# A change to a kernel

A Trainium2 kernel in raw Bass. Each change is traced through the code before it is run; then its result is given, and at the end why.

## The inputs

From the reference program:

~~~python
kernel_name = 'mk_recurrent_d2_jaxref_r8_ea5fa5'
~~~

The reference program's inputs, by name, type and shape:

~~~text
L0_attn_x: float32 [2, 512, 512]
L0_ffn_gate_w: float32 [512, 8]
L0_ffn_up_w: float32 [512, 1024]
L0_ffn_down_w: float32 [1024, 512]
L0_ffn_fc1_w: float32 [512, 256]
L0_ffn_fc2_w: float32 [256, 512]
L0_ffn_expert_w: float32 [256, 256]
L0_ffn_ln_gamma: float32 [512]
L0_ffn_ln_beta: float32 [512]
L1_attn_norm_w: float32 [512]
L1_attn_in_proj_w: float32 [18560, 512]
L1_attn_conv_w: float32 [10240, 4]
L1_attn_conv_b: float32 [10240]
L1_attn_dt_bias: float32 [128]
L1_attn_A_log: float32 [128]
L1_attn_Dp: float32 [128]
L1_attn_gnorm_w: float32 [8192]
L1_attn_out_proj_w: float32 [512, 8192]
L1_ffn_gate_q: int32 [1792, 512]
L1_ffn_gate_s: float32 [1792, 4]
L1_ffn_up_q: int32 [1792, 512]
L1_ffn_up_s: float32 [1792, 4]
L1_ffn_down_q: int32 [512, 1792]
L1_ffn_down_s: float32 [512, 14]
~~~

## The kernel

This version passes the check below. Parts that the changes do not touch are left out, as marked.

~~~python
from contextlib import ExitStack
import concourse.bass as bass
from concourse import mybir
F32 = mybir.dt.float32
U32 = mybir.dt.uint32
I32 = mybir.dt.int32
F32R = mybir.dt.float32r
ALU = mybir.AluOpType
ACT = mybir.ActivationFunctionType
P = 128
T = 1024
NT = T // P
D = 512
KD = D // P
NB = 2
SEQ = T // NB
TB = SEQ // P
TOPK = 6
EPS = 1e-5
UP = 1024
KU = UP // P
LAT = 256
KL = LAT // P
NE = 8
HEADS = 128
HP = 64
GROUPS = 8
NST = 128
HG = HEADS // GROUPS
CG = HG * HP
KC = CG // P
DI = HEADS * HP
CONV = 4
INT = 1792
KI = INT // P
GU = 2 * KD * P
TURN_STEP = 6
GROUP_N = 3 * NT * HG + 4 * HG
class Sems:
    def __init__(self, nc, ctx):
        self.nc, self.ctx = nc, ctx
    def __call__(self, name):
        return self.ctx.enter_context(self.nc.semaphore(name))
def chain_on(eng, sem):
    n = [0]
    def link(ins):
        n[0] += 1
        ins.then_inc(sem, 1)
        eng.wait_ge(sem, n[0])
    return link
def three_passes(nc, dst, l_hi, l_lo, r_hi, r_lo, start, stop):
    nc.tensor.matmul(dst, l_hi, r_hi, start=start, stop=False)
    nc.tensor.matmul(dst, l_hi, r_lo, start=False, stop=False)
    return nc.tensor.matmul(dst, l_lo, r_hi, start=False, stop=stop)
def layer0(nc, a, x1, x1_mv, ident, x1_dram, x1_stored, table):
    with ExitStack() as ctx:
        sem = Sems(nc, ctx)
        def sb(name, shape, dt=F32):
            return ctx.enter_context(nc.sbuf_tensor(name, shape, dt))
# ... lines 60 to 102 left out
        ps_a = ctx.enter_context(nc.psum_tensor("ps_a", [P, 4, 512], F32))
        ps_d = ctx.enter_context(nc.psum_tensor("ps_d", [P, 4, 512], F32))
# ... lines 105 to 135 left out
        A_N, D_N = 2 * KD + KU + 2 * KL, 3 * TB
        def a_dft(n, m): return NT + A_N * n + m
        def a_up(n, m): return NT + A_N * n + KD + m
        def a_lat(n, m): return NT + A_N * n + KD + KU + m
        def a_exo(n, m): return NT + A_N * n + KD + KU + KL + m
        def a_rout(n, t): return NT + A_N * n + KD + KU + 2 * KL + t
        def d_corr(n, t): return D_N * n + t
        def d_log(n, t): return D_N * n + TB + t
        def d_shared(n, t): return D_N * n + 2 * TB + t
# ... lines 145 to 173 left out
            def turn(eng_sem, i, base=4):
                if i >= base:
                    pe.wait_ge(eng_sem, i - base + 1)
# ... lines 177 to 253 left out
        def up_hi(act, k):
            nc.scalar.activation(upw_hi[:, k, :], upw[:, k, :], ACT.Copy).then_inc(up_hi_ready, 1)
# ... lines 256 to 319 left out
        def _(dve):
            link = chain_on(dve, dve_chain)
            def xn_rest(t):
                c = slice(t * P, (t + 1) * P)
                dve.wait_ge(act_took, t + 1)
                nc.vector.tensor_tensor(xnT_lo[:, :, c], ps_a[:, t % 4, :].rearrange("p (k c) -> p k c", k=KD),
                                        xnT_hi[:, :, c].bitcast(F32), ALU.subtract).then_inc(xn_lo_ready, 1)
            for t in range(NT):
                dve.wait_ge(x_loaded[t], 16)
                link(nc.vector.bn_stats(stats[:, t, :], x1[:, t, :]))
                link(nc.vector.bn_aggr(mv[:, t, :], stats[:, t, :]))
                nc.vector.tensor_scalar(mv[:, t, 1:2], mv[:, t, 1:2], EPS, None, ALU.add).then_inc(var_ready, 1)
            dve.wait_ge(std_ready, 1)
            link(nc.vector.reciprocal(rstd[:], std[:]))
# ... lines 334 to 430 left out
def layer1_inputs(nc, a, xn, mv, x1_stored, ident, ones, h_hi, h_lo, group_dram, acs_dram, g_dram):
    with ExitStack() as ctx:
        sem = Sems(nc, ctx)
        def sb(name, shape, dt=F32):
            return ctx.enter_context(nc.sbuf_tensor(name, shape, dt))
# ... lines 436 to 469 left out
        ps = ctx.enter_context(nc.psum_tensor("m_ps", [P, 8, 512], F32))
# ... lines 471 to 515 left out
        def g_store(sp, j):
            sp.wait_ge(g_ready, j + 1)
            sp.dma_start(g_dram[:, j, :], g[:, j % 4, :]).then_inc(g_stored[j % 4], 16)
        def pe_gate_up(pe, m):
            pe.wait_ge(gu_lo_ready, m + 1)
            for n in range(NB):
                if m:
                    pe.wait_ge(inner_ready[n], m)
                for part in range(2):
                    for k in range(KD):
                        at = slice((part * KD + k) * P, (part * KD + k + 1) * P)
                        c = slice(n * SEQ, (n + 1) * SEQ)
                        mm = three_passes(nc, ps[:, 2 * n + part, :], gu_hi[:, m % 2, at], gu_lo[:, m % 2, at],
                                          xn_hi[:, k, c], xn_lo[:, k, c], k == 0, k == KD - 1)
                mm.then_inc(gate_up_done[n], 1)
        def pe_down(pe, i):
# ... lines 532 to 543 left out
            mm.then_inc(down_done, 1)
        def pe_turn(src, first):
            for t in range(NT):
                mm = nc.tensor.transpose(ps[:, first + t // 4, (t % 4) * P:(t % 4 + 1) * P],
                                         src[:, t * P:(t + 1) * P], ident[:])
            mm.then_inc(turned, 1)
        def act_gate_up(act, m):
            act.wait_ge(gu_scaled, m + 1)
            if m >= 2:
                act.wait_ge(gate_up_done[NB - 1], m - 1)
            nc.scalar.activation(gu_hi[:, m % 2, :], gu_w[:, m % 2, :], ACT.Copy).then_inc(gu_hi_ready, 1)
        def act_down(act, i):
            act.wait_ge(d_scaled, i + 1)
            if i >= 2:
                act.wait_ge(down_done, i - 1)
            nc.scalar.activation(d_hi[:, i % 2, :], d_w[:, i % 3, :], ACT.Copy).then_inc(d_hi_ready, 1)
        def act_in(act, i):
            n = i // KI
            act.wait_ge(inner_ready[n], i % KI + 1)
            if i >= 2:
                act.wait_ge(down_done, i - 1)
            nc.scalar.activation(in_hi[:, i % 2, :], gated[:, 0, :] if n == 0 else inner1[:, i % KI, :],
                                 ACT.Copy).then_inc(in_hi_ready, 1)
        def act_out(act, j):
            act.wait_ge(down_done, KI * (j // TB + 1))
            if j >= 4:
                act.wait_ge(g_stored[j % 4], 16 * (j // 4))
            bank = j + 4 if j < TB else j - TB
            nc.scalar.activation(g[:, j % 4, :], ps[:, bank, :], ACT.Silu).then_inc(g_ready, 1)
        def act_exp(act, n):
            act.wait_ge(v_ready, n + 1)
            if n:
                act.wait_ge(acs_ready, n * TB)
            nc.scalar.activation(av, v[:, n, :], ACT.Abs).then_inc(act_chain, 1)
            act.wait_ge(act_chain, n + 1)
            nc.scalar.activation(e, av, ACT.Exp, scale=-1.0).then_inc(e_ready, 1)
        def act_decay(act, n):
            for t in range(n * TB, (n + 1) * TB):
                act.wait_ge(acs_ready, t + 1)
                last = acs[:, (t + 1) * P - 1:(t + 1) * P]
                ins = nc.scalar.activation(decay[:, t * P:(t + 1) * P], acs[:, t * P:(t + 1) * P], ACT.Exp,
                                           bias=last, scale=-1.0)
            ins.then_inc(decay_ready, 1)
            for i, t in enumerate((n * TB + 1, n * TB + 2)):
                ins = nc.scalar.activation(lastdecay[:, 2 * n + i:2 * n + i + 1],
                                           acs[:, (t + 1) * P - 1:(t + 1) * P], ACT.Exp)
            ins.then_inc(decay_ready, 1)
        def dve_log_terms(link, n):
            dve = nc.vector
            dve.wait_ge(e_ready, n + 1)
            dve.tensor_scalar(u1, e, 1.0, None, ALU.add).then_inc(u1_ready, 1)
            dve.wait_ge(u1_ready, n + 1)
            link(dve.tensor_scalar(av, u1, -1.0, None, ALU.add))
            link(dve.tensor_scalar(z, av, 0.0, None, ALU.is_equal))
            link(dve.tensor_tensor(av, av, z, ALU.add))
            link(dve.reciprocal(step, av))
            link(dve.tensor_tensor(step, step, e, ALU.mult))
            link(dve.tensor_tensor(z, z, e, ALU.mult))
# ... lines 602 to 615 left out
        def dve_decay(n):
            dve, c = nc.vector, slice(n * SEQ, (n + 1) * SEQ)
            dve.wait_ge(decay_ready, 2 * (n + 1))
            dve.tensor_tensor(decay[:, c], decay[:, c], dt[:, c], ALU.mult).then_inc(dd_ready, 1)
            for i in (2 * n, 2 * n + 1):
                dve.tensor_scalar(diag[:, i, :], ident[:], lastdecay[:, i:i + 1], None,
                                  ALU.mult).then_inc(diag_ready, 1)
        def dve_group():
            def banks(b):
                return ps[:, b:b + 2, :].rearrange("p b (t g h) -> p (b t) g h", t=4, g=GROUPS)
            def part(i):
                return group[:, :, i * NT * HG:(i + 1) * NT * HG].rearrange("p g (t h) -> p t g h", t=NT)
            dve = nc.vector
            for i, (at, bank) in enumerate(((0, 0), (2, 2), (1, 0))):
                dve.wait_ge(turned, i + 1)
                dve.tensor_copy(part(at), banks(bank)).then_inc(group_ready, 1)
            dve.wait_ge(turned, 4)
            dve.tensor_copy(group[:, :, 3 * NT * HG:].rearrange("p g (c h) -> p c g h", c=4),
                            ps[:, 2, :].rearrange("p (c g h) -> p c g h", c=4, g=GROUPS)).then_inc(group_ready, 1)
        def dve_in_lo(dve, i):
            dve.wait_ge(in_hi_ready, i + 1)
            nc.vector.tensor_tensor(in_lo[:, i % 2, :], gated[:, 0, :] if i < KI else inner1[:, i % KI, :],
                                    in_hi[:, i % 2, :].bitcast(F32), ALU.subtract).then_inc(in_lo_ready, 1)
        def dve_scale_gate_up(dve, m):
            dve.wait_ge(gu_loaded[m % 2], 32 * (m // 2 + 1))
            nc.vector.tensor_tensor(gu_w[:, m % 2, :], gu_q[:, m % 2, :], gu_w[:, m % 2, :],
                                    ALU.mult).then_inc(gu_scaled, 1)
        def dve_scale_down(dve, i):
            dve.wait_ge(d_loaded[i % 3], 32 * (i // 3 + 1))
            nc.vector.tensor_tensor(d_w[:, i % 3, :], d_q[:, i % 3, :], d_w[:, i % 3, :],
                                    ALU.mult).then_inc(d_scaled, 1)
# ... lines 647 to 669 left out
            def load_gate_up(m):
                if m >= 2:
                    sp.wait_ge(gu_lo_ready, m - 1)
                sp.dma_start(gu_q[:, m % 2, :], a["gu_q"][m]).then_inc(gu_loaded[m % 2], 16)
                sp.dma_start(gu_w[:, m % 2, :], a["gu_s"][m:m + 1, :].to_broadcast((P, GU))
                             ).then_inc(gu_loaded[m % 2], 16)
            def load_down(i):
                if i >= 3:
                    sp.wait_ge(d_lo_ready, i - 2)
                m = i % KI
                sp.dma_start(d_q[:, i % 3, :], a["d_q"][m]).then_inc(d_loaded[i % 3], 16)
                sp.dma_start(d_w[:, i % 3, :], a["d_s"][m:m + 1, :].to_broadcast((P, D))
                             ).then_inc(d_loaded[i % 3], 16)
# ... lines 683 to 810 left out
        def _(dve):
            link = chain_on(dve, dve_chain)
            nc.vector.tensor_scalar(var_eps[:], mv[:, :, 1], EPS, None, ALU.add).then_inc(var_ready, 1)
            dve.wait_ge(std_ready, 1)
            link(nc.vector.reciprocal(rstd[:], std[:]))
# ... lines 816 to 820 left out
            link(nc.vector.tensor_tensor(meansq[:], meansq[:], mv[:, :, 1], ALU.mult))
            nc.vector.tensor_scalar(meansq[:], meansq[:], EPS, None, ALU.add).then_inc(meansq_ready, 1)
            for t in range(2, NT):
                nc.vector.tensor_scalar(xn[:, t, :], xn[:, t, :], mv[:, t, 0:1], rstd[:, t:t + 1],
# ... lines 825 to 865 left out
            def rest_gate_up(m):
                pool.wait_ge(gu_hi_ready, m + 1)
                nc.gpsimd.tensor_tensor(gu_lo[:, m % 2, :], gu_w[:, m % 2, :], gu_hi[:, m % 2, :].bitcast(F32),
                                        ALU.subtract).then_inc(gu_lo_ready, 1)
            def rest_down(i):
                pool.wait_ge(d_hi_ready, i + 1)
                nc.gpsimd.tensor_tensor(d_lo[:, i % 2, :], d_w[:, i % 3, :], d_hi[:, i % 2, :].bitcast(F32),
                                        ALU.subtract).then_inc(d_lo_ready, 1)
# ... lines 874 to 889 left out
BC_SLOT = 2
LOADS = [("HG", k) for k in range(BC_SLOT)] + [("BC", 0)] + [("HG", k) for k in range(BC_SLOT, KC)]
NLOAD = len(LOADS)
CONVS = [2 + k for k in range(BC_SLOT)] + [1, 0] + [2 + k for k in range(BC_SLOT, KC)]
NCONV = len(CONVS)
C_AT, B_AT = CONVS.index(1), CONVS.index(0)
def slot_jobs(k):
    def ahead(i):
        return i // KC, i % KC
    before, after = ("Y", "X") if k < BC_SLOT else ("X", "Y")
# ... lines 900 to 908 left out
JOBS = [job for k in range(KC) for _, job in slot_jobs(k)]
ROLE = {job: role for k in range(KC) for role, job in slot_jobs(k)}
PER = {"ST": KC, "DIAG": KC, "OFF": KC, "H": NCONV, "T": KC, "G": KC, "CB": 1, "BT": 1}
BANKS = 4
def mixer(nc, a, acc, ident, ones, h_hi, h_lo, group_dram, acs_dram, x1_dram, g_dram, out):
    with ExitStack() as ctx:
        sem = Sems(nc, ctx)
        def sb(name, shape, dt=F32):
            return ctx.enter_context(nc.sbuf_tensor(name, shape, dt))
        mask = sb("s_mask", [P, P])
        par = sb("s_par", [P, 2, 66])
        steps = sb("s_steps", [P, 2, 3, TB, HG])
        cdecay = sb("s_cdecay", [P, 2, 2, HG])
        skip4 = sb("s_skip4", [P, 2, KC])
        w_raw = sb("s_w_raw", [P, 2, 2 * KD * P])
# ... lines 924 to 950 left out
        ps = ctx.enter_context(nc.psum_tensor("s_ps", [P, BANKS, 512], F32))
        ps_o = ctx.enter_context(nc.psum_tensor("s_ps_o", [P, TB, 512], F32))
# ... lines 953 to 990 left out
        class Unit:
            def __init__(self, g, b, first=False, last=False):
                self.g, self.b, self.u, self.first, self.last = g, b, 2 * g + b, first, last
                self.scans = not (isinstance(g, int) and g < 0)
            def ahead(self, n):
                if n == 1:
                    return Unit(self.g + self.b, 1 - self.b, first=not self.scans)
                return self if n == 0 else Unit(self.g - 1 + self.b, 1 - self.b)
            def at(self, per, i):
                return self.u * per + i + 1
        def exists(un, job):
            return not un.last if job[1] else un.scans
        def bank_free(pe, un, job):
            pos, owner = JOBS.index(job) - 1, un
            while True:
                if pos < 0:
                    if not owner.scans:
                        return
                    pos, owner = pos + len(JOBS), before(owner)
                if bank_of(owner, JOBS[pos]) == bank_of(un, job) and exists(owner, JOBS[pos]):
                    kind, ahead, i = JOBS[pos]
                    u = (un.u if owner is un else un.u - 1) + ahead
                    pe.wait_ge(freed[kind], u * PER[kind] + i + 1)
                    return
                pos -= 1
        def before(un):
            return Unit(-1, 1) if un.first else un.ahead(-1)
        freed = {**took, "DIAG": y_lo_ready, "H": tile_ready}
        def bank_of(un, job):
            return {"B": 0, "C": 1, "X": 2 + un.b, "Y": 3 - un.b}[ROLE[job]]
        def bank(un, job):
            return ps[:, bank_of(un, job), :]
        def load_slot(v, c):
            return (v.b + c) % 2, NLOAD * v.g + (NLOAD * v.b + c) // 2 + 1
        def loads_of(k):
            return [c for c in range(NLOAD) if LOADS[c] == ("HG", k) or k == BC_SLOT and LOADS[c][0] == "BC"]
        def loads_at_start(k):
            return loads_of(k) if k == 0 else [LOADS.index(("HG", k))] if k == BC_SLOT else []
        def loads_ahead(k):
            return [c for c in loads_of(k + 1) if c not in loads_at_start(k + 1)] if k + 1 < KC else []
        def conv_tile(v, i):
            j = CONVS[i]
            return bT[:, v.b, :] if j == 0 else cT[:, v.b, :] if j == 1 else hid[:, j - 2, :]
        def channel_tile_before(un, k):
            if not (un.scans if k == 0 else not un.last):
                return None
            i = CONVS.index(2 + (k - 1) % KC)
            return un.ahead(1 if k else 0), i, bank(un if k else before(un), ("H", 1, i))
        UNITS = NB * GROUPS
        x1_b = w_raw[:].rearrange("p b (h d) -> p (b h) d", d=D)
        g_b = w_lo[:].rearrange("p b (h d) -> p (b h) d", d=D).bitcast(F32)
        def ffn_b(t):
            return g_b[:, t % TB, :]
        def sp_back(sp, n):
            if n == 0:
                sp.wait_ge(w_lo_ready, UNITS * NLOAD)
            else:
                sp.wait_ge(out_ready, TB)
            sp.dma_start(x1_b, x1_dram[:, n * TB:(n + 1) * TB, :]).then_inc(back[n], 16)
            if n == 0:
                sp.wait_ge(tile_ready, UNITS * NCONV)
            sp.dma_start(g_b, g_dram[:, n * TB:(n + 1) * TB, :]).then_inc(back[n], 16)
        def product(eng, tensor_tensor, t):
            eng.wait_ge(op_took, (UNITS - NB + t // TB) * TB + t % TB + 1)
            eng.wait_ge(back[t // TB], 32)
            tensor_tensor(acc[:, t, :], acc[:, t, :], ffn_b(t), ALU.mult).then_inc(product_ready, 1)
        def dve_total(dve, t):
            dve.wait_ge(product_ready, t + 1)
            dve.wait_ge(back[t // TB], 32)
            nc.vector.tensor_tensor(acc[:, t, :], acc[:, t, :], x1_b[:, t % TB, :], ALU.add).then_inc(out_ready, 1)
        def sp_out(sp, tiles):
            for t in tiles:
                sp.wait_ge(out_ready, t + 1)
                sp.dma_start(out[:, t, :], acc[:, t, :]).then_inc(out_stored, 16)
        def sp_params(sp, v, wait):
            if wait is not None:
                sp.wait_ge(y_hi_ready, wait)
                sp.wait_ge(y_lo_ready, wait)
            sp.dma_start(par[:, v.b], a["par"][:, bass.ds(v.g, 1), :].rearrange("p g c -> p (g c)")
                         ).then_inc(par_loaded[v.b], 16)
            src = group_dram[:, bass.ds(v.g, 1), 0:3 * NT * HG].rearrange("p g (s t h) -> p (g s) (t h)", s=3, t=NT)
            sp.dma_start(steps[:, v.b].rearrange("p s t h -> p s (t h)"),
                         src[:, :, v.b * TB * HG:(v.b + 1) * TB * HG]).then_inc(par_loaded[v.b], 16)
            at = 3 * NT * HG + v.b * 2 * HG
            sp.dma_start(cdecay[:, v.b].rearrange("p c h -> p (c h)"),
                         group_dram[:, bass.ds(v.g, 1), at:at + 2 * HG].rearrange("p g c -> p (g c)")
                         ).then_inc(par_loaded[v.b], 16)
        def sp_load(sp, v, c, free=True):
            slot, _ = load_slot(v, c)
            if free:
                sp.wait_ge(w_lo_ready, v.u * NLOAD + c - 1)
            sp.dma_start(w_raw[:, slot, :], a["w_in"][bass.ds(v.g * NLOAD + c, 1), :, :].rearrange("o p n -> (o p) n")
                         ).then_inc(w_loaded[slot], 16)
        def sp_rows(sp, v, k, free=True):
            for h in (2 * k, 2 * k + 1):
                if free:
                    sp.wait_ge(diff_ready, v.u * HG + h - 3)
                    sp.wait_ge(scale_ready, v.u * HG + h - 3)
                sp.dma_start(rows[:, h % 4, :], acs_dram[bass.ds(v.g * HG + h, 1), v.b * SEQ:(v.b + 1) * SEQ]
                             .to_broadcast((P, SEQ))).then_inc(rows_loaded[h % 4], 16)
        def sp_unit(sp, un):
            v = un.ahead(1)
            if not un.scans:
                sp.dma_start(mask[:], a["mask"]).then_inc(mask_loaded, 16)
            for k in range(KC):
                if un.scans:
                    if not (un.first and k < 2):
                        sp.wait_ge(wo_lo_ready, un.u * KC + k - 1)
                    sp.dma_start(wo_raw[:, k % 2, :], a["w_out"][bass.ds(un.g * KC + k, 1), :, :]
                                 .rearrange("o p n -> (o p) n")).then_inc(wo_loaded[k % 2], 16)
                job = ("T", *divmod(k + 2, KC))
                if exists(un, job):
                    sp_rows(sp, un.ahead(job[1]), job[2], free=un.scans)
                if not un.last:
                    for c in loads_of(k):
                        sp_load(sp, v, c, free=un.scans or c >= 2)
                    if k == 0:
                        sp_params(sp, v, None if un.first or not un.scans else un.u * KC)
                elif k == 1:
                    sp_back(sp, 0)
        def sp_last(sp):
            sp_out(sp, range(TB))
            sp_back(sp, 1)
            sp_out(sp, range(TB, NT))
            sp.wait_ge(out_stored, 16 * NT)
        def pe_project(pe, v, c, half, dst, kind):
            slot, _ = load_slot(v, c)
            pe.wait_ge(w_hi_ready, v.at(NLOAD, c))
            pe.wait_ge(w_lo_ready, v.at(NLOAD, c))
            cols = slice(v.b * SEQ, (v.b + 1) * SEQ)
            for k in range(KD):
                at = slice((half * KD + k) * P, (half * KD + k + 1) * P)
                mm = three_passes(nc, dst, w_hi[:, slot, at], w_lo[:, slot, at], h_hi[:, k, cols], h_lo[:, k, cols],
                                  k == 0, k == KD - 1)
            mm.then_inc(done[kind], 1)
        def pe_cb(pe, v, dst):
            pe.wait_ge(tile_ready, v.at(NCONV, B_AT))
            for i in range(TB):
                c = slice(i * P, (i + 1) * P)
                mm = nc.tensor.matmul(dst[:, c], bT[:, v.b, c], cT[:, v.b, c], start=True, stop=True)
            mm.then_inc(done["CB"], 1)
        def pe_bt(pe, v, dst):
            for i in range(TB - 1):
                c = slice(i * P, (i + 1) * P)
                mm = nc.tensor.transpose(dst[:, c], bT[:, v.b, c], ident[:])
            mm.then_inc(done["BT"], 1)
        def pe_turn(pe, v, k, dst):
            pe.wait_ge(tile_ready, v.at(NCONV, CONVS.index(2 + k)))
            for i in range(TB):
                c = slice(i * P, (i + 1) * P)
                mm = nc.tensor.transpose(dst[:, c], hid[:, k, c], ident[:])
            mm.then_inc(done["T"], 1)
        def pe_state(pe, v, k, dst):
            pe.wait_ge(took["BT"], v.at(1, 0))
            pe.wait_ge(took["T"], v.at(KC, k))
            for i in range(TB - 1):
                mm = nc.tensor.matmul(dst[:, i * P:(i + 1) * P], b_l[:, v.b, i, :], hdd[:, k % 2, i, :],
                                      start=True, stop=True)
            mm.then_inc(done["ST"], 1)
        def pe_op(pe, v, k, tiles):
            if tiles[0] == 0:
                for s in (wo_hi_ready, wo_lo_ready, y_hi_ready, y_lo_ready):
                    pe.wait_ge(s, v.at(KC, k))
            for t in tiles:
                c = slice(t * P, (t + 1) * P)
                mm = three_passes(nc, ps_o[:, t, :], y_hi[:, k % 2, c], y_lo[:, k % 2, c], wo_hi[:, k % 2, :],
                                  wo_lo[:, k % 2, :], k == 0, k == KC - 1)
            if tiles[-1] == TB - 1:
                mm.then_inc(op_done, 1)
        def pe_ssq(pe, v, dst):
            pe.wait_ge(ssq_ready, v.at(KC - 1, KC - 2))
            for t in range(TB):
                mm = nc.tensor.matmul(dst[:, 3 * P + t:3 * P + t + 1], ssq[:, t * P:(t + 1) * P], ones[:, 0:1], start=True, stop=True)
            mm.then_inc(ssq_done, 1)
        def pe_diag(pe, v, k, dst):
            pe.wait_ge(m_ready, v.at(HG, 2 * k + 1))
            pe.wait_ge(took["T"], v.at(KC, k))
            for j in range(TB):
                c = slice(j * P, (j + 1) * P)
                for e in range(2):
                    mm = nc.tensor.matmul(dst[e * HP:(e + 1) * HP, c], hdt[:, k % 2, j, e * HP:(e + 1) * HP],
                                          lm[:, (2 * k + e) % 4, c], start=True, stop=True)
            mm.then_inc(done["DIAG"], 1)
        def pe_off(pe, v, k, dst):
            pe.wait_ge(took["ST"], v.at(KC, k))
            for j in range(TB - 1):
                mm = nc.tensor.matmul(dst[:, j * P:(j + 1) * P], state[:, k % 2, j, :],
                                      cT[:, v.b, (j + 1) * P:(j + 2) * P], start=True, stop=True)
            mm.then_inc(done["OFF"], 1)
        def pe_unit(pe, un):
            prev = before(un)
            for k in range(KC):
                done_pair = (un, k - 1) if k else (prev, KC - 1)
                for _, job in slot_jobs(k):
                    kind, n, i = job
                    if kind == "T" and done_pair[0].scans:
                        if done_pair[1] == 0 and not un.first:
                            pe.wait_ge(op_took, un.u * TB)
                        pe_op(pe, *done_pair, (0, 1))
                        pe_op(pe, *done_pair, (2, 3))
                    if not exists(un, job):
                        continue
                    v = un.ahead(n)
                    dst = bank(un, job)
                    bank_free(pe, un, job)
                    if kind == "CB":
                        pe_cb(pe, v, dst)
                    elif kind == "BT":
                        pe_bt(pe, v, dst)
                    elif kind == "ST":
                        if k == 0 and un.scans and not un.first:
                            pe_ssq(pe, prev, dst)
                        pe_state(pe, v, i, dst)
                    elif kind == "T":
                        pe_turn(pe, v, i, dst)
                    elif kind == "H":
                        j = CONVS[i]
                        c, half = (LOADS.index(("BC", 0)), j) if j < 2 else (LOADS.index(("HG", j - 2)), 0)
                        pe_project(pe, v, c, half, dst, "H")
                    elif kind == "G":
                        pe_project(pe, v, LOADS.index(("HG", i)), 1, dst, "G")
                    elif kind == "DIAG":
                        pe_diag(pe, v, k, dst)
                    else:
                        pe_off(pe, v, k, dst)
        def pe_last(pe):
            v = Unit(GROUPS - 1, 1)
            pe_op(pe, v, KC - 1, (0, 1))
            pe_op(pe, v, KC - 1, (2, 3))
            pe.wait_ge(took["OFF"], v.at(KC, KC - 1))
            pe_ssq(pe, v, bank(v, ("OFF", 0, KC - 1)))
        def act_w(act, v, c, first=False):
            slot, n = load_slot(v, c)
            act.wait_ge(w_loaded[slot], 16 * n)
            if not (first and c < 2):
                act_done(act, v, c - 2)
            nc.scalar.activation(w_hi[:, slot, :], w_raw[:, slot, :], ACT.Copy).then_inc(w_hi_ready, 1)
        def act_done(eng, v, c):
            u = v.u if c >= 0 else v.u - 1
            kind, k = LOADS[c % NLOAD]
            eng.wait_ge(done["H"], u * NCONV + (B_AT if kind == "BC" else CONVS.index(2 + k)) + 1)
        def act_diff(act, v, k, first=False):
            if not first:
                act.wait_ge(done["DIAG"], v.u * KC + k - 1)
            for h in (2 * k, 2 * k + 1):
                act.wait_ge(rows_loaded[h % 4], 16 * (v.u * (HG // 4) + h // 4 + 1))
                for i in range(TB):
                    c = slice(i * P, (i + 1) * P)
                    ins = nc.scalar.activation(lm[:, h % 4, c], rows[:, h % 4, c], ACT.Relu,
                                               bias=steps[:, v.b, 2, i, h:h + 1], scale=-1.0)
                ins.then_inc(diff_ready, 1)
        def act_exps(act, v, k):
            for h in (2 * k, 2 * k + 1):
                act.wait_ge(diff_ready, v.at(HG, h))
                nc.scalar.activation(lm[:, h % 4, :], lm[:, h % 4, :], ACT.Exp, scale=-1.0).then_inc(exp_ready, 1)
        def act_scale(act, v, k, first=False):
            if not first:
                act.wait_ge(took["OFF"], v.u * KC + k - 1)
            for h in (2 * k, 2 * k + 1):
                e = h % 2
                nc.scalar.activation(scale[e * HP:(e + 1) * HP, k % 2, :], rows[e * HP:(e + 1) * HP, h % 4, P:],
                                     ACT.Exp).then_inc(scale_ready, 1)
        def act_tap(act, v, i, src):
            j = CONVS[i]
            act.wait_ge(done["H"], v.at(NCONV, i))
            act.wait_ge(par_loaded[v.b], 48 * (v.g + 1))
            if not v.first or i >= 2:
                act.wait_ge(tile_ready, v.u * NCONV + i - 1)
            nc.scalar.activation(cv[:, i % 2, :], src, ACT.Identity,
                                 bias=par[:, v.b, 40 + j:41 + j],
                                 scale=par[:, v.b, 4 * j + 3:4 * j + 4]).then_inc(tap_ready, 1)
        def act_tanh(act, v, i, th):
            act.wait_ge(took["H"], v.at(NCONV, i))
            nc.scalar.activation(th, cv[:, i % 2, :], ACT.Tanh, scale=0.5).then_inc(th_ready, 1)
        def act_gate(act, v, k, src):
            act.wait_ge(done["G"], v.at(KC, k))
            if not v.first or k:
                act.wait_ge(took["G"], v.u * KC + k)
            nc.scalar.activation(tg[:], src, ACT.Tanh, scale=0.5).then_inc(tg_ready, 1)
        def act_y(act, un, k):
            act.wait_ge(y_ready, un.at(KC, k))
            if not (un.first and k < 2):
                act.wait_ge(op_done, un.u * KC + k - 1)
            nc.scalar.activation(y_hi[:, k % 2, :], bank(un, ("DIAG", 0, k)), ACT.Copy,
                                 scale=par[:, un.b, 58 + k:59 + k]).then_inc(y_hi_ready, 1)
        def act_sq(act, un, k):
            if k >= 2:
                act.wait_ge(ssq_ready, un.u * (KC - 1) + max(k - 2, 1))
            elif not un.first:
                act.wait_ge(ssq_ready, un.u * (KC - 1))
            nc.scalar.activation(sq[:, k % 2, :], bank(un, ("DIAG", 0, k)), ACT.Square).then_inc(sq_ready, 1)
        def act_wo(act, un, k):
            act.wait_ge(wo_loaded[k % 2], 16 * (un.u * (KC // 2) + k // 2 + 1))
            if not (un.first and k < 2):
                act.wait_ge(op_done, un.u * KC + k - 1)
            nc.scalar.activation(wo_hi[:, k % 2, :], wo_raw[:, k % 2, :], ACT.Copy).then_inc(wo_hi_ready, 1)
        def act_rms(act, v):
            act.wait_ge(ssq_took, v.at(1, 0))
            nc.scalar.activation(rms[:], meansq[:], ACT.Sqrt).then_inc(rms_ready, 1)
        def act_unit(act, un):
            v = un.ahead(1)
            for k in range(KC):
                tile = channel_tile_before(un, k)
                job = ("T", *divmod(k + 2, KC))
                two_on = (un.ahead(job[1]), job[2]) if exists(un, job) else None
                b_and_c = k == BC_SLOT and not un.last
                if tile:
                    act_tap(act, *tile)
                if not un.last:
                    for c in loads_at_start(k):
                        act_w(act, v, c, not un.scans)
                    if not b_and_c:
                        for c in loads_ahead(k):
                            act_w(act, v, c, not un.scans)
                if un.scans:
                    act_wo(act, un, k)
                if two_on:
                    act_diff(act, *two_on, not un.scans)
                    act_scale(act, *two_on, not un.scans)
                if tile:
                    act_tanh(act, *tile)
                if k == 0 and un.scans and not un.first:
                    act_rms(act, un.ahead(-1))
                if two_on:
                    act_exps(act, *two_on)
                if un.scans:
                    act_y(act, un, k)
                    act_sq(act, un, k)
                if b_and_c:
                    c_bank, b_bank = bank(un, ("H", 1, C_AT)), bank(un, ("H", 1, B_AT))
                    act_tap(act, v, C_AT, c_bank)
                    act_tap(act, v, B_AT, b_bank)
                    act_tanh(act, v, C_AT, c_bank)
                if not un.last:
                    act_gate(act, v, k, bank(un, ("G", 1, k)))
                if b_and_c:
                    act_tanh(act, v, B_AT, b_bank)
                    for c in loads_ahead(k):
                        act_w(act, v, c, not un.scans)
        def dve_state(dve, v, k, src, c):
            if c == 0:
                dve.wait_ge(done["ST"], v.at(KC, k))
                if k >= 2 or not v.first:
                    dve.wait_ge(done["OFF"], v.u * KC + k - 1)
                nc.vector.tensor_copy(state[:, k % 2, 0, :], src[:, 0:P]).then_inc(state_chain, 1)
                return
            dve.wait_ge(state_chain, (v.u * KC + k) * 2 + c)
            for e in range(2):
                h, cols = 2 * k + e, slice(e * HP, (e + 1) * HP)
                ins = nc.vector.scalar_tensor_tensor(
                    state[:, k % 2, c, cols], state[:, k % 2, c - 1, cols], cdecay[:, v.b, c - 1, h:h + 1],
                    src[:, c * P + e * HP:c * P + (e + 1) * HP], ALU.mult, ALU.add)
            ins.then_inc(state_chain if c == 1 else took["ST"], 1)
        def dve_turn(dve, v, k, src):
            dve.wait_ge(done["T"], v.at(KC, k))
            pair = slice(2 * k, 2 * k + 2)
            by_head = src.rearrange("p (c h e) -> p c h e", c=TB, h=2)
            nc.vector.tensor_tensor(hdd[:, k % 2].rearrange("p c (h e) -> p c h e", h=2), by_head[:, 0:TB - 1],
                                    steps[:, v.b, 1, 0:TB - 1, pair].unsqueeze(3).to_broadcast((P, TB - 1, 2, HP)),
                                    ALU.mult)
            nc.vector.tensor_tensor(hdt[:, k % 2].rearrange("p c (h e) -> p c h e", h=2), by_head,
                                    steps[:, v.b, 0, :, pair].unsqueeze(3).to_broadcast((P, TB, 2, HP)),
                                    ALU.mult).then_inc(took["T"], 1)
        def dve_conv(dve, v, i, src, d):
            j = CONVS[i]
            if d == 1:
                dve.wait_ge(tap_ready, v.at(NCONV, i))
            else:
                dve.wait_ge(conv_chain, (v.u * NCONV + i) * 2 + d - 1)
            dst = cv[:, i % 2, d:]
            nc.vector.scalar_tensor_tensor(dst, src[:, 0:SEQ - d], par[:, v.b, 4 * j + 3 - d:4 * j + 4 - d],
                                           dst, ALU.mult, ALU.add).then_inc(conv_chain if d < 3 else took["H"], 1)
        def dve_silu(dve, v, i, th):
            dve.wait_ge(th_ready, v.at(NCONV, i))
            nc.vector.scalar_tensor_tensor(conv_tile(v, i), th, 1.0, cv[:, i % 2, :], ALU.add,
                                           ALU.mult).then_inc(tile_ready, 1)
        def dve_gate(dve, v, k, src):
            dve.wait_ge(tg_ready, v.at(KC, k))
            nc.vector.scalar_tensor_tensor(gate[:, k, :], tg[:], 1.0, src, ALU.add, ALU.mult).then_inc(took["G"], 1)
        def dve_cb(dve, v, src):
            dve.wait_ge(done["CB"], v.at(1, 0))
            nc.vector.tensor_tensor(cbt[:, v.b], src.rearrange("p (c i) -> p c i", c=TB),
                                    mask[:].unsqueeze(1).to_broadcast((P, TB, P)), ALU.mult).then_inc(took["CB"], 1)
        def dve_bt(dve, v, src):
            dve.wait_ge(done["BT"], v.at(1, 0))
            nc.vector.tensor_copy(b_l[:, v.b].rearrange("p c n -> p (c n)"), src[:, 0:3 * P]).then_inc(took["BT"], 1)
        def dve_skip(dve, v):
            dve.wait_ge(par_loaded[v.b], 48 * (v.g + 1))
            nc.vector.tensor_scalar(skip4[:, v.b], par[:, v.b, 50:58], 4.0, None, ALU.mult).then_inc(skip_ready, 1)
        def dve_y_lo(dve, un, k):
            dve.wait_ge(sq_ready, un.at(KC, k))
            nc.vector.scalar_tensor_tensor(y_lo[:, k % 2, :], bank(un, ("DIAG", 0, k)), par[:, un.b, 58 + k:59 + k],
                                           y_hi[:, k % 2, :].bitcast(F32), ALU.mult,
                                           ALU.subtract).then_inc(y_lo_ready, 1)
        def dve_ssq(dve, v, src):
            dve.wait_ge(ssq_done, v.at(1, 0))
            nc.vector.tensor_scalar(meansq[:], src[:, 3 * P:3 * P + TB], 1.0 / CG, 256 * EPS, ALU.mult,
                                    ALU.add).then_inc(ssq_took, 1)
        def dve_out(dve, v):
            dve.wait_ge(rms_ready, v.at(1, 0))
            nc.vector.reciprocal(rrms[:], rms[:]).then_inc(rrms_ready, 1)
            dve.wait_ge(rrms_ready, v.at(1, 0))
            dve.wait_ge(op_done, v.at(KC, KC - 1))
            for t in range(TB):
                nc.vector.scalar_tensor_tensor(acc[:, v.b * TB + t, :], ps_o[:, t, :], rrms[:, t:t + 1],
                                               acc[:, v.b * TB + t, :], ALU.mult, ALU.add).then_inc(op_took, 1)
        def dve_yoff(dve, un, k):
            dve.wait_ge(done["OFF"], un.at(KC, k))
            dve.wait_ge(scale_ready, un.at(HG, 2 * k + 1))
            nc.vector.tensor_tensor(yoff[:], bank(un, ("OFF", 0, k))[:, 0:3 * P], scale[:, k % 2, :],
                                    ALU.mult).then_inc(took["OFF"], 1)
        def dve_y_skip(dve, un, k):
            y = bank(un, ("DIAG", 0, k))
            dve.wait_ge(done["DIAG"], un.at(KC, k))
            dve.wait_ge(skip_ready, un.at(1, 0))
            nc.vector.scalar_tensor_tensor(y, hid[:, k, :], skip4[:, un.b, k:k + 1], y, ALU.mult,
                                           ALU.add).then_inc(y_chain, 1)
        def dve_y_carried(dve, un, k):
            y = bank(un, ("DIAG", 0, k))[:, P:]
            dve.wait_ge(y_chain, (un.u * KC + k) * 2 + 1)
            dve.wait_ge(took["OFF"], un.at(KC, k))
            nc.vector.tensor_tensor(y, y, yoff[:], ALU.add).then_inc(y_chain, 1)
        def dve_y_gated(dve, un, k):
            y = bank(un, ("DIAG", 0, k))
            dve.wait_ge(y_chain, (un.u * KC + k) * 2 + 2)
            nc.vector.tensor_tensor(y, y, gate[:, k, :], ALU.mult).then_inc(y_ready, 1)
        def dve_unit(dve, un):
            v = un.ahead(1)
            if not un.scans:
                dve.wait_ge(mask_loaded, 16)
            for k in range(KC):
                st_job, turn_job = ("ST", *divmod(k + 1, KC)), ("T", *divmod(k + 2, KC))
                tile = channel_tile_before(un, k)
                st = (un.ahead(st_job[1]), st_job[2], bank(un, st_job)) if exists(un, st_job) else None
                if un.scans:
                    dve_yoff(dve, un, k)
                if tile:
                    dve_conv(dve, *tile, 1)
                    dve_conv(dve, *tile, 2)
                if st:
                    dve_state(dve, *st, 0)
                    if k == 0 and un.scans and not un.first:
                        dve_ssq(dve, un.ahead(-1), st[2])
                if un.scans:
                    dve_y_skip(dve, un, k)
                if st:
# ... lines 1437 to 1439 left out
                if st:
                    dve_state(dve, *st, 2)
                if k == 5 and not un.last:
                    dve_cb(dve, v, bank(un, ("CB", 1, 0)))
                if k == 6 and not un.last:
                    dve_bt(dve, v, bank(un, ("BT", 1, 0)))
                if un.scans:
                    dve_y_carried(dve, un, k)
                    dve_y_gated(dve, un, k)
                if tile:
                    dve_silu(dve, *tile)
                if exists(un, turn_job):
                    dve_turn(dve, un.ahead(turn_job[1]), turn_job[2], bank(un, turn_job))
                if k == 3 and not un.last:
                    dve_skip(dve, v)
                if k == 0 and un.scans and not un.first:
                    dve_out(dve, un.ahead(-1))
                if un.scans:
                    dve_y_lo(dve, un, k)
                if k == BC_SLOT and not un.last:
                    c_bank, b_bank = bank(un, ("H", 1, C_AT)), bank(un, ("H", 1, B_AT))
                    for d in (1, 2, 3):
# ... lines 1462 to 1467 left out
                    dve_silu(dve, v, B_AT, b_bank)
                elif not un.last:
                    dve_gate(dve, v, k, bank(un, ("G", 1, k)))
                if un.last and 3 <= k < 3 + TB:
                    dve_total(dve, k - 3)
        def dve_last(dve):
            v = Unit(GROUPS - 1, 1)
            dve_ssq(dve, v, bank(v, ("OFF", 0, KC - 1)))
            dve_out(dve, v)
            for t in range(TB, NT):
                product(dve, nc.vector.tensor_tensor, t)
            for t in range(TB, NT):
                dve_total(dve, t)
        def pool_w(pool, v, c):
            slot, _ = load_slot(v, c)
            pool.wait_ge(w_hi_ready, v.at(NLOAD, c))
            nc.gpsimd.tensor_tensor(w_lo[:, slot, :], w_raw[:, slot, :], w_hi[:, slot, :].bitcast(F32),
                                    ALU.subtract).then_inc(w_lo_ready, 1)
        def pool_sum(pool, un, k):
            pool.wait_ge(sq_ready, un.at(KC, k))
            if k > 1:
                pool.wait_ge(ssq_ready, un.u * (KC - 1) + k - 1)
            elif not un.first:
                pool.wait_ge(ssq_done, un.u)
            nc.gpsimd.tensor_tensor(ssq[:], sq[:, 0, :] if k == 1 else ssq[:], sq[:, k % 2, :],
                                    ALU.add).then_inc(ssq_ready, 1)
        def pool_m(pool, v, k):
            pool.wait_ge(took["CB"], v.at(1, 0))
            for h in (2 * k, 2 * k + 1):
                pool.wait_ge(exp_ready, v.at(HG, h))
                nc.gpsimd.tensor_tensor(lm[:, h % 4, :], lm[:, h % 4, :], cbt[:, v.b].rearrange("p c i -> p (c i)"),
                                        ALU.mult).then_inc(m_ready, 1)
        def pool_wo(pool, un, k):
            pool.wait_ge(wo_hi_ready, un.at(KC, k))
            nc.gpsimd.tensor_tensor(wo_lo[:, k % 2, :], wo_raw[:, k % 2, :], wo_hi[:, k % 2, :].bitcast(F32),
                                    ALU.subtract).then_inc(wo_lo_ready, 1)
        def pool_unit(pool, un):
            v = un.ahead(1)
            for k in range(KC):
                job = ("ST", *divmod(k + 1, KC))
                b_and_c = k == BC_SLOT and not un.last
                if exists(un, job):
                    pool_m(pool, un.ahead(job[1]), job[2])
                if not un.last:
                    for c in loads_at_start(k):
                        pool_w(pool, v, c)
                    if not b_and_c:
                        for c in loads_ahead(k):
                            pool_w(pool, v, c)
                if un.scans:
                    pool_wo(pool, un, k)
                    if k:
                        pool_sum(pool, un, k)
                if b_and_c:
                    for c in loads_ahead(k):
                        pool_w(pool, v, c)
                if un.last and 2 <= k < 2 + TB:
                    product(pool, nc.gpsimd.tensor_tensor, k - 2)
        def schedule(eng, unit, end):
            unit(eng, Unit(-1, 1))
            unit(eng, Unit(0, 0, first=True))
            with eng.Fori(0, GROUPS - 1) as g:
                unit(eng, Unit(g, 1))
                unit(eng, Unit(g + 1, 0))
            unit(eng, Unit(GROUPS - 1, 1, last=True))
            if end:
                end(eng)
        with nc.Block() as block:
            @block.sync
            def _(sp):
                schedule(sp, sp_unit, sp_last)
            @block.tensor
            def _(pe):
                schedule(pe, pe_unit, pe_last)
            @block.scalar
            def _(act):
                schedule(act, act_unit, lambda e: act_rms(e, Unit(GROUPS - 1, 1)))
            @block.vector
            def _(dve):
                schedule(dve, dve_unit, dve_last)
            @block.gpsimd
            def _(pool):
                schedule(pool, pool_unit, None)
def program(nc, a, out):
    with ExitStack() as ctx:
        def sb(name, shape, dt=F32):
            return ctx.enter_context(nc.sbuf_tensor(name, shape, dt))
        def dram(name, shape):
            return nc.dram_tensor(name, shape, F32, kind="Internal").ap()
# ... lines 1557 to 1572 left out
def shape_tables(np):
    t = np.arange(D)
    f = np.arange(D // 2)
    ang = 2 * np.pi * ((t[:, None] * f[None, :]) % D) / D
    cos, sin = np.cos(ang), np.sin(ang)
    sin[:, 0] = np.cos(np.pi * t)
# ... lines 1579 to 1581 left out
    tau = np.minimum(t, D - t)
    ci = np.cos(2 * np.pi * ((f[:, None] * tau[None, :]) % D) / D) * weight[:, None]
    si = ci.copy()
    si[0] = np.cos(np.pi * tau) / D
    idft = np.concatenate([ci, si], 0)
    def lay(m):
        return np.ascontiguousarray(m.reshape(KD, P, -1).transpose(1, 0, 2)).astype(np.float32)
    row = np.arange(T).reshape(NT, P).T[:, :, None] * (2 * D)
    return {"ident": np.eye(P, dtype=np.float32), "mask": np.triu(np.ones((P, P), np.float32)), "dft": lay(dft), "idft": lay(idft),
            "rowbase": np.broadcast_to(row, (P, NT, 8)).astype(np.uint32)}
def kernel(**inputs):
# ... lines 1593 to 1595 left out
    def c(v):
        return np.ascontiguousarray(v)
# ... lines 1598 to 1605 left out
    order = [t for g in range(GROUPS)
             for kind, k in LOADS
             for t in ((GROUPS * KC + g * KC + k, g * KC + k) if kind == "HG"
                       else (2 * GROUPS * KC + g, (2 * KC + 1) * GROUPS + g))]
    tiles = w_in[order].reshape(-1, 2, P, KD, P)
# ... lines 1611 to 1625 left out
    def steps(m):
        return m.reshape(KI, P, KD, P).transpose(0, 3, 2, 1)
# ... lines 1628 to 1634 left out
    a = {k: nc.dram_tensor(f"in_{k}", v.shape, mybir.dt.from_np(v.dtype), kind="ExternalInput").ap()
         for k, v in arrays.items()}
    out = nc.dram_tensor("out", (T, D), F32, kind="ExternalOutput").ap()
# ... lines 1638 to 1641 left out
~~~

## The check

Each version is built for the chip and then run in the instruction-level simulator with its race detector on. The run must end, and the outputs must be finite and agree with the reference within bounds. A version can fail by a data race, a semaphore race, a deadlock, NaN or inf, wrong values, a read of memory that it has not written, or a refusal by the build. The simulator fills memory that was never written with NaN and refuses most reads of bytes that still belong to an earlier tile.

## Change 1, to the kernel above

~~~diff
--- before.py
+++ after.py
@@ -1024,10 +1024,6 @@
             return (v.b + c) % 2, NLOAD * v.g + (NLOAD * v.b + c) // 2 + 1
         def loads_of(k):
             return [c for c in range(NLOAD) if LOADS[c] == ("HG", k) or k == BC_SLOT and LOADS[c][0] == "BC"]
-        def loads_at_start(k):
-            return loads_of(k) if k == 0 else [LOADS.index(("HG", k))] if k == BC_SLOT else []
-        def loads_ahead(k):
-            return [c for c in loads_of(k + 1) if c not in loads_at_start(k + 1)] if k + 1 < KC else []
         def conv_tile(v, i):
             j = CONVS[i]
             return bT[:, v.b, :] if j == 0 else cT[:, v.b, :] if j == 1 else hid[:, j - 2, :]
@@ -1093,21 +1089,21 @@
             if not un.scans:
                 sp.dma_start(mask[:], a["mask"]).then_inc(mask_loaded, 16)
             for k in range(KC):
+                if not un.last:
+                    if k == (2 if un.scans else 0):
+                        sp_params(sp, v, None if un.first or not un.scans else un.u * KC)
+                    for c in loads_of(k):
+                        sp_load(sp, v, c, free=un.scans or c >= 2)
+                elif k == 1:
+                    sp_back(sp, 0)
+                job = ("T", *divmod(k + 2, KC))
+                if exists(un, job):
+                    sp_rows(sp, un.ahead(job[1]), job[2], free=un.scans)
                 if un.scans:
                     if not (un.first and k < 2):
                         sp.wait_ge(wo_lo_ready, un.u * KC + k - 1)
                     sp.dma_start(wo_raw[:, k % 2, :], a["w_out"][bass.ds(un.g * KC + k, 1), :, :]
                                  .rearrange("o p n -> (o p) n")).then_inc(wo_loaded[k % 2], 16)
-                job = ("T", *divmod(k + 2, KC))
-                if exists(un, job):
-                    sp_rows(sp, un.ahead(job[1]), job[2], free=un.scans)
-                if not un.last:
-                    for c in loads_of(k):
-                        sp_load(sp, v, c, free=un.scans or c >= 2)
-                    if k == 0:
-                        sp_params(sp, v, None if un.first or not un.scans else un.u * KC)
-                elif k == 1:
-                    sp_back(sp, 0)
         def sp_last(sp):
             sp_out(sp, range(TB))
             sp_back(sp, 1)
@@ -1297,11 +1293,8 @@
                 if tile:
                     act_tap(act, *tile)
                 if not un.last:
-                    for c in loads_at_start(k):
+                    for c in loads_of(k):
                         act_w(act, v, c, not un.scans)
-                    if not b_and_c:
-                        for c in loads_ahead(k):
-                            act_w(act, v, c, not un.scans)
                 if un.scans:
                     act_wo(act, un, k)
                 if two_on:
@@ -1325,8 +1318,6 @@
                     act_gate(act, v, k, bank(un, ("G", 1, k)))
                 if b_and_c:
                     act_tanh(act, v, B_AT, b_bank)
-                    for c in loads_ahead(k):
-                        act_w(act, v, c, not un.scans)
         def dve_state(dve, v, k, src, c):
             if c == 0:
                 dve.wait_ge(done["ST"], v.at(KC, k))
@@ -1505,22 +1496,15 @@
             v = un.ahead(1)
             for k in range(KC):
                 job = ("ST", *divmod(k + 1, KC))
-                b_and_c = k == BC_SLOT and not un.last
+                if not un.last:
+                    for c in loads_of(k):
+                        pool_w(pool, v, c)
                 if exists(un, job):
                     pool_m(pool, un.ahead(job[1]), job[2])
-                if not un.last:
-                    for c in loads_at_start(k):
-                        pool_w(pool, v, c)
-                    if not b_and_c:
-                        for c in loads_ahead(k):
-                            pool_w(pool, v, c)
                 if un.scans:
                     pool_wo(pool, un, k)
                     if k:
                         pool_sum(pool, un, k)
-                if b_and_c:
-                    for c in loads_ahead(k):
-                        pool_w(pool, v, c)
                 if un.last and 2 <= k < 2 + TB:
                     product(pool, nc.gpsimd.tensor_tensor, k - 2)
         def schedule(eng, unit, end):
~~~

### Trace

1. Hunks in order.
   - (a) `loads_at_start` and `loads_ahead` are deleted.
   - (b) `sp_unit`: order per k becomes params, `w_raw` loads (or `sp_back`), `rows`, `wo_raw`. For scanning units `sp_params` moves from k==0 to k==2. Touches `par`, `steps`, `cdecay`, `w_raw`, `w_lo` (through `g_b`), `rows`, `wo_raw` and their load semaphores.
   - (c) `act_unit`: every `act_w` of slot k now runs in slot k, so `w_hi`/`w_hi_ready` come one slot later.
   - (d) The trailing `act_w` in the `b_and_c` branch goes.
   - (e) `pool_unit`: `pool_w` runs first in slot k, before `pool_m`; the late group goes. Touches `w_lo`, `w_lo_ready`, `lm`.

2. Names. Printed users of the deleted helpers are only in `act_unit` and `pool_unit`, and all are replaced. Pool's `b_and_c` loses both its definition and its uses; ScalarE's copy is still defined. The hidden lines of `dve_unit` lie inside DVE state and convolution work.

3. Load order. `LOADS` is HG0, HG1, BC, HG2..HG7, so NLOAD=9. `loads_of` gives [0], [1], [2,3], [4], [5], [6], [7], [8] for k=0..7. The old ScalarE order was 0, 1 in slot 0; 2 in slot 1; 3 then 4 in slot 2; 5 in slot 3, and so on. Both are 0..8 ascending, so the counts `v.at(NLOAD, c)` and `16 * n` still name the same load on SP, ScalarE and Pool.

4. Does any PE job need a weight before ScalarE's new place for it? `slot_jobs` is partly left out. Printed consumers bound it: `act_gate(act, v, k, ...)` handles G k in slot k, after `act_w`. `channel_tile_before` takes channel k-1 in slot k, and for k=0 takes channel 7 from `before(un)` with job `("H", 1, i)`. H 7 is therefore inside the previous slot cycle. H 0, with the same ahead of 1, cannot precede slot 0, whose first load is c=0. One channel per slot gives H k in slot k, with C and B in slot 2, where their taps stand.

5. Is a cycle possible through the later `act_w`? At slot k it follows only all of ScalarE slot k-1 and `act_tap` of channel k-1. That tap needs `done["H"]` for k-1 (PE slot k-1), params, and the tile two earlier. `act_y(k-1)` needs `y_ready`, hence OFF and DIAG of slot k-1. DIAG k-1 needs `m_ready`, made in Pool slot k-2 from exps of ScalarE slot k-3. Nothing there uses weight k. A middle trip, k=3, c=4: `act_done(2)` waits for the BC projection `B_AT`, finished in slot 2, whose taps ScalarE has already passed. The edges run forward.

6. Slot 2, with two loads. c=2 waits for H 0 and c=3 for H 1, both earlier slots. Pool writes `w_lo` for 2 and 3 first, then `pool_m` of pair 3, whose `exp_ready` came from ScalarE slot 1. The C and B taps follow both `act_w` calls, so PE has what it needs.

7. Are `w_hi`/`w_lo` overwritten while G still reads them? `act_w` waits only for H of c-2. For slot k that is channel k-2 (for c=3, channel 1; for c=4, BC). `act_gate` of that channel waited on `done["G"]` in an earlier ScalarE slot, and the Trainium skill's PSUM page says the ScalarE queue is strict FIFO. Pool's write waits `w_hi_ready`, so it inherits this. The later placement leaves more distance than before. `w_raw` is refilled after `w_lo_ready >= v.u * NLOAD + c - 1`, after both readers of c-2.

8. Params at k==2: does slot 1 starve? `act_tap` of channel 0 in ScalarE slot 1 waits `par_loaded[v.b] >= 48 * (v.g + 1)`, while SP issues those DMAs in its own slot 2. To get there SP passes: c=0 at `w_lo_ready >= 9u-1` and c=1 at `>= 9u`, with u = v.u, both reached by the previous unit's load 8. Rows for pairs 2 and 3 wait on pairs 0 and 1, diffed and scaled in slots 6 and 7 of the previous unit. `wo` k=0,1 wait at most `un.u * KC`. All is previous-unit work.

9. In slot 2 itself params stand before the loads. This matters: c=3 needs `w_lo_ready` of c=1, which needs ScalarE past the slot 1 tap, which needs params. Since `sp_params` is issued first, and its waits `y_hi_ready`, `y_lo_ready >= un.u * KC` concern the previous unit, the chain opens. In the first scanning unit the wait is None and buffer 1 is fresh. In Unit(-1, 1) params still issue at k==0.

10. Who reads params before they land? Taps wait on `par_loaded`; DVE convolutions wait on `tap_ready`; `dve_skip` in slot 3 waits itself. `steps` for v is first read by `act_diff` in slot 6 and by `dve_turn` in slot 6, behind those waits on their engines; `cdecay` in slot 7 likewise. Overwriting: v shares its buffer with un-1, whose last y rest is covered by the unchanged waits. Moving later removes nothing.

11. Rows and `wo` after the loads. Slot k loads need Pool's c-2, at latest slot k-1. Pair k+2 rows need pair k, from ScalarE slot k-2. `wo` needs `wo_lo` through pair k-2. None needs slot k of ScalarE, so `act_diff` and `act_wo` in slot k are served. In Unit(-1, 1), `free=False` rows occur only at k=6,7 for fresh `rows` buffers.

12. Last unit: `sp_back(0)` now precedes rows and `wo` of k=1. It blocks on `tile_ready >= UNITS * NCONV` = 160, met by channel 7 in DVE slot 0. Could that silu need the delayed SP slot 1 DMAs? Before it DVE needs yoff, state pair 1, skip, carried and gated y of pair 0; ScalarE before `act_tanh` needs `wo` 0 and rows of pair 2. Those are SP slot 0. No cycle.

13. Did rows' or `wo`'s waits formerly protect `g_b` in `w_lo`? The last H reads finish before the silu. G 7 was waited on by `act_gate` in slot 7, then ScalarE's tanh, `th_ready`, silu, `tile_ready`. For `w_raw`, `w_lo_ready >= 144` comes after both readers. The ordering stands on the retained waits.

14. Pool reorder. `pool_w` of slot k now heads `pool_m` of pair k+1. It waits for ScalarE slot k `act_w`, which needs Pool only through slot k-1 work (H k-1, sums). `pool_m` is needed by DIAG k+1, in the next slot. `pool_sum` keeps its place and waits, and no cycle forms.

15. Weighing. No shape, operand or storage changes. The riskiest access is the params DMA issued in SP slot 2 for a tap in ScalarE slot 1; it is closed by `sp_params` standing before `for c in loads_of(k)` and by waits only on the previous unit. The remaining uncertainty is the hidden part of `slot_jobs`, constrained by the printed consumers. The forecast is a pass, with less weight prefetch.

Verdict before the run: it passes the check (chance of passing: 88 in 100).

### Result

The version passed the check.

## Why change 1 passed

A near version deadlocked:

~~~text
DeadlockException: Deadlock detected!
simulate(): machine quiescent with 8 timeline(s) still parked — deadlock:
  Core 0: ACT waits for SP, SP waits for PL, PL waits for ACT.
  The program has branches, so an instruction said to be still to come may never run.
  Core 0: ACT is stuck at I-7862 (EventSemaphore, just before kernel.py:1255): s_par_loaded1 (Sem199) is 0 and must be >= 48. SP I-4036 (DMACopy, kernel.py:1065) would add 16, but comes 1 instruction after I-4035, where SP is stuck; 5 more instructions would add to it.
[cut]
~~~

From that version to this one:

~~~diff
--- before.py
+++ after.py
@@ -1091,8 +1091,8 @@
             for k in range(KC):
                 if not un.last:
+                    if k == (2 if un.scans else 0):
+                        sp_params(sp, v, None if un.first or not un.scans else un.u * KC)
                     for c in loads_of(k):
                         sp_load(sp, v, c, free=un.scans or c >= 2)
-                    if k == (2 if un.scans else 0):
-                        sp_params(sp, v, None if un.first or not un.scans else un.u * KC)
                 elif k == 1:
                     sp_back(sp, 0)
~~~

The riskiest place is slot 2 of `sp_unit`, which issues two loads, c=2 and c=3. For c=3, `sp.wait_ge(w_lo_ready, v.u * NLOAD + c - 1)` asks that Pool has finished load 1. Pool's `pool_w` for load 1 waits for `w_hi_ready`. After hunk 3, ScalarE's `act_w` for load 1 runs in slot 1, behind the channel 0 `act_tap`, which waits `par_loaded[v.b]` at `48 * (v.g + 1)`. So the params must be issued before the c=3 wait. Here `sp_params` stands ahead of `for c in loads_of(k)`, and its own waits, at `un.u * KC`, count only units before `un`.

The near version put `sp_params` after that loop. Its message shows the ring: ACT waits for SP, SP for PL, PL for ACT, with `s_par_loaded1` at 0 against 48 and the adding DMACopy one instruction after the one where SP is stuck. Value 48 on buffer 1 fits `v` = Unit(0, 1), with `un` the first scanning unit. SP's wait is not named; likely it is c=3, at 9 + 2 = 11.

The rule, in-order issue on SP with a wait that needs a later DMA, comes from the code and the message. In the kernel before the change, load 1's `act_w` stood in slot 0, ahead of that tap.

On a chip. No chip run of this version is shown, and a pass in the simulator leaves that open.

The trace in hindsight. Step 9 decided it: "c=3 needs `w_lo_ready` of c=1, which needs ScalarE past the slot 1 tap, which needs params". The near run shows exactly that ring.

Step 1 is false in part: "so `w_hi`/`w_hi_ready` come one slot later". Loads 0 and 3 already ran in slots 0 and 2; load 4 was late in slot 2, and 1, 2 and 5 to 8 were one slot early. For the same reason step 7's "leaves more distance than before" fails for loads 0 and 3, whose place is unchanged. Neither changes the finding.

Step 4 rested on the left-out lines of `slot_jobs`, and step 2 guessed at those of `dve_unit`. The pass settles, for the simulator, the doubt about projection order.

To carry over. When a prefetch is moved behind a wait on another engine, follow that wait to the DMA that satisfies it, and check that the issuing queue reaches this DMA before any wait that needs the moved work.
